# A change to a kernel

A Trainium2 kernel in raw Bass. Each change is traced through the code before it is run; then its result is given, and at the end why.

## The inputs

From the reference program:

~~~python
kernel_name = 'mk_gnn_preln_d4_gnn_r32_c1ab6c'
~~~

The reference program's inputs, by name, type and shape:

~~~text
x: float32 [3125, 128]
src: int32 [103125]
dst: int32 [103125]
edge_type_8: int32 [103125]
L0_gnn_W_root: float32 [128, 128]
L0_gnn_W_rel: float32 [128, 128]
L0_gnn_b_rel: float32 [128]
L0_gnn_gamma: float32 [128]
L0_gnn_beta: float32 [128]
L1_gnn_W_self0: float32 [128, 128]
L1_gnn_W_neigh0: float32 [128, 128]
L1_gnn_b0: float32 [128]
L1_gnn_W_self1: float32 [128, 128]
L1_gnn_W_neigh1: float32 [128, 128]
L1_gnn_b1: float32 [128]
L2_gnn_W_src: float32 [128, 128]
L2_gnn_b_src: float32 [128]
L2_gnn_W_dst: float32 [128, 128]
L2_gnn_b_dst: float32 [128]
L2_gnn_att: float32 [8, 16]
L2_gnn_bias_out: float32 [128]
L2_gnn_ln_gamma: float32 [128]
L2_gnn_ln_beta: float32 [128]
L3_gnn_w1: float32 [8, 128, 128]
L3_gnn_sl1: float32 [128, 128]
L3_gnn_b1: float32 [128]
L3_gnn_w2: float32 [8, 128, 128]
L3_gnn_sl2: float32 [128, 128]
L3_gnn_b2: float32 [128]
~~~

## The kernel

This version passes the check below. Parts that the changes do not touch are left out, as marked.

~~~python
from contextlib import ExitStack
import concourse.bass as bass
from concourse import mybir
F32 = mybir.dt.float32
I32 = mybir.dt.int32
I16 = mybir.dt.int16
F16 = mybir.dt.float16
B16 = mybir.dt.bfloat16
ALU = mybir.AluOpType
ACT = mybir.ActivationFunctionType
AX = mybir.AxisListType
ENG = mybir.EngineType
P = 128
N = 3125
E = 103125
NT = -(-N // P)
NP = NT * P
LAST = N - (NT - 1) * P
ET = -(-E // P)
U = 13
IT = ET // U
PARTS = ((0, 3), (3, 6), (6, 9), (9, 11), (11, U))
W = 4096 + P
PAIRS = 33
PW = PAIRS * P
PIECES = 2 * ET
PT = U
RING = 3
SEG = 4 * P
R = 8
HEADS = 8
HD = P // HEADS
RW = P + HEADS
NCH = 8
CH = NP // NCH
EPS = 1e-5
BIG = 1e30
STRIDE = 512 - P
BANKS = 8
LAST_TILE = [(E - N + STRIDE * (j + 1) - 1) // P for j in range(BANKS - 1)] + [ET - 1]
LASTFIRST = NP - P
HI = NT
WD = 4
CELLS = HI * WD
KT = 7
STEPS_OF = 19
SLOTS = STEPS_OF + 1
EPOCHS = 84
MOMENTS_FROM, VARIANCE_AT, ROOT_AT, SHIFT_AT, RELU_FROM = 16, 42, 44, 48, 54
STEPS = EPOCHS * STEPS_OF
QUARTER = STEPS // 4
GROUP = 4
WORDS = SLOTS // 2
FEW = 8
WINDOWS = EPOCHS // GROUP
SPANNED = GROUP * STEPS_OF + 1
CHUNK = 112
CHUNKS = 7
DST = CHUNK * WD
BLOCKS = CHUNK * CHUNKS
assert (WINDOWS - 1) * GROUP * STEPS_OF - (ET - 1) >= CHUNK and GROUP * (4 + KT) <= RELU_FROM and RELU_FROM + NT <= EPOCHS
assert EPOCHS % GROUP == 0 and STEPS % 4 == 0 and STEPS >= ET + BLOCKS - 1 and KT * P >= BLOCKS
BEGUN = ((0, 4), (0, KT), (0, KT), (0, KT))
HELD = ((0, 4), (0, KT), (0, KT), (3, KT))
SIGNED = 4
MIDDLE = N // 2
assert QUARTER <= 4 * P and 3 * QUARTER - (BLOCKS - 1) >= 3 * P and BLOCKS * WD - (BLOCKS - 1) > N - ET and MIDDLE < 1567
assert BLOCKS * WD >= N and SLOTS % 4 == 0 and SLOTS // 4 * CELLS <= 512
assert PIECES <= PT * P and N + ET + P - 1 <= PW and ET % U == 0 and ET * P >= E and CH * 4 <= 2048
class Lane:
    def __init__(self, eng, sem):
        self.eng, self.sem, self.n = eng, sem, 0
    def after(self, *marks):
        if self.n:
            self.eng.wait_ge(self.sem, self.n)
        for sem, n in marks:
            self.eng.wait_ge(sem, n)
        return self.eng
    def need(self, *marks):
        for sem, n in marks:
            self.eng.wait_ge(sem, n)
        return self.eng
    def did(self, ins):
        ins.then_inc(self.sem, 1)
        self.n += 1
        return (self.sem, self.n)
    def now(self):
        return (self.sem, self.n)
class Dma:
    def __init__(self, sem):
        self.sem, self.n = sem, 0
    def did(self, ins):
        ins.then_inc(self.sem, 16)
        self.n += 16
        return (self.sem, self.n)
    def now(self):
        return (self.sem, self.n)
def build(nc, a, out):
    with ExitStack() as ctx:
        def sem(name):
            return ctx.enter_context(nc.semaphore(name))
        def sb(name, shape, dt=F32):
            return ctx.enter_context(nc.sbuf_tensor(name, shape, dt))
        V = Lane(nc.vector, sem("s_dve"))
        A = Lane(nc.scalar, sem("s_act"))
        T = Lane(nc.tensor, sem("s_pe"))
        G = Lane(nc.gpsimd, sem("s_pool"))
# ... lines 108 to 111 left out
        START = 16
# ... lines 113 to 117 left out
        X = sb("X", [P, NT, P])
        H = sb("H", [P, NT, P])
        trio = sb("trio", [P, 3 * NP])
        HT = trio[:, 0:NP]
# ... lines 122 to 124 left out
        pairs = trio[:, 0:PW]
        srcs = sb("srcs", [P, ET + U], I32)
        relidx = sb("relidx", [P, ET + U], I32)
        rel = sb("rel", [P, ET + U])
        d0 = sb("d0", [P, ET + U + 1], I32)
        d0row = sb("d0row", [1, IT + 1, 16], I32)
        offrow = sb("offrow", [1, IT + 1, 16], I32)
        pairrow = sb("pairrow", [1, IT + 1, 16], I32)
        pieceidx = sb("piece_column", [P, PT], I32)
        pieced = sb("piece_dst", [P, PT], I32)
        paircol = sb("pair_column", [P, PAIRS])
        below = {n: sb("tiles_" + n, [P, PAIRS]) for n in ("begun", "ended")}
        pairrel = sb("pair_node", [P, PAIRS])
        attw = sb("att_product", [P, P])
        pairoff = sb("pair_place", [1, PAIRS], I32)
        iota_i = sb("iota_i", [P, P], I32)
        iota = sb("iota", [P, P])
        ident = sb("ident", [P, P])
        ones = sb("ones", [P, P])
        zeros = sb("zeros", [P, 512], F16)
        Wt = {n: sb("w_" + n, [P, P]) for n in ("L0_rel", "L0_root", "L1_s0", "L1_n0", "L1_s1", "L1_n1",
                                                "L3_sl1", "L3_sl2")}
        wrel = sb("wrel", [P, R, P])
        bcol = {n: sb("c_" + n, [P, 1]) for n in ("L0_b_rel", "L0_gamma", "L0_beta",
                                                    "L3_b1", "L3_b2")}
        bfull = {n: sb("f_" + n, [P, P]) for n in ("L1_b0", "L1_b1", "L2_bias_out",
                                                   "L2_ln_gamma", "L2_ln_beta", "L2_att")}
        w_sd = sb("w_sd", [P, 2 * RW])
        b_sd = sb("b_sd", [P, 2 * RW])
        st = {n: sb("st_" + n, [P, NT]) for n in ("sum", "var", "sd", "rstd", "diff", "shift")}
        halves_of = sb("tile_moments", [P, NT, 6])
        spare = sb("table_spare", [P, 1])
        bn = {n: sb("bn_" + n, [P, 1]) for n in ("sd", "rstd", "scale", "shift")}
        bn_chunks, bn_all = sb("bn_moments", [P, NCH, 6]), sb("bn_mean_var", [P, 2])
        sums = ctx.enter_context(nc.psum_tensor("sums", [P, BANKS * 512], F32))
        pb = [sums[:, i * 512:(i + 1) * 512] for i in range(BANKS)]
        bank = sums[:, :].rearrange("p (j c) -> p j c", c=512)
        def dram(name, shape, dt=F32):
            return nc.dram_tensor(name, shape, dt, kind="Internal").ap()
        adj = dram("adj", [P, (KT * P + SPANNED) * CELLS])
        xs_t, xd_t = dram("xs_t", [NP, RW]), dram("xd_t", [W, RW])
        rel_t = [dram(f"rel_table{j}", [R * NP, P]) for j in (0, 1)]
        rel_tile = dram("rel_tile", [KT * P, P], F16)
        reg_row = dram("reg_row", [1, EPOCHS * WORDS], I32)
        step_row = dram("step_row", [1, STEPS + 1 + EPOCHS], F16)
        seg_tile = dram("seg_tile", [KT * P, SEG])
        piece_t = dram("piece_t", [HEADS, PT * P // 2, 4])
        scale_t = dram("scale_t", [PW, HEADS])
        s_in = Dma(sem("s_in"))
        s_x = Dma(sem("s_x"))
        s_par = Dma(sem("s_par"))
        mz = V.did(V.after().memset(X[:, NT - 1, :], 0.0))
        V.did(V.after().memset(srcs[:, ET:ET + U], 0))
        V.did(V.after().memset(rel[:, ET:ET + U], 0.0))
        V.did(V.after().memset(relidx[:, ET:ET + U], 0))
        d0z = V.did(V.after().memset(d0[:, ET:ET + U + 1], 0))
        V.did(V.after().memset(zeros[:, :], 0.0))
        onz = V.did(V.after().memset(ones[:, :], 1.0))
        dense = ExitStack()
        def tmp(stack, name, shape, dt=F32):
            return stack.enter_context(nc.sbuf_tensor(name, shape, dt))
        ground = ExitStack()
        arena = tmp(ground, "chunk_and_window", [P, CHUNK * CELLS])
        los = tmp(dense, "edge_lo", [P, EPOCHS, STEPS_OF], F16)
        cells = tmp(dense, "edge_cell", [P, EPOCHS, SLOTS], F16)
        iota_lo = tmp(dense, "iota_lo", [P, P, STEPS_OF], F16)
        iota_cell = tmp(dense, "iota_cell", [P, CELLS, 2], F16)
        stepwords = tmp(dense, "step_words", [EPOCHS, 16], I32)
        steprow = stepwords[:, :].bitcast(I16)
        dstf = invdeg[:, 4 * P:(4 + KT) * P].rearrange("p (k e) -> p k e", e=P)
        relf = invdeg[:, (4 + KT) * P:(4 + 2 * KT) * P].bitcast(F16)[:, 0:KT * P].rearrange("p (k e) -> p k e", e=P)
        twice = invdeg[:, (4 + 2 * KT) * P:(4 + 3 * KT) * P].rearrange("p (k e) -> p k e", e=P)
        seg = H[:, :, :].rearrange("p t d -> p (t d)")[:, 0:KT * 3 * P].rearrange("p (k a e) -> p k a e", k=KT, a=3)
        regrow = tmp(dense, "regrow", [1, EPOCHS * WORDS], I32)
        epochrow = tmp(dense, "epochrow", [1, WINDOWS, 16], I32)
        windowrow = tmp(dense, "windowrow", [1, WINDOWS], I32)
        early = ExitStack()
        srow = arena[:, 0:KT * P].bitcast(I32).rearrange("p (k e) -> p k e", e=P)
        lower = arena[:, KT * P:KT * P + KT * ET // 2].bitcast(B16)
        past = arena[:, 3720:3720 + KT * STEPS // 2].bitcast(F16).rearrange("p (k s) -> p k s", s=STEPS)
        iota_si = arena[:, 3720 + KT * STEPS // 2:3720 + KT * STEPS // 2 + STEPS].bitcast(I32)
        drow = tmp(early, "dst_rows", [P, KT, P], I32)
        dlast = tmp(early, "dst_last", [P, ET], I32)
        hi_i = tmp(early, "hi_i", [P, KT, P], I32)
        digits = tmp(early, "digits", [P, 3, KT, P], F16)
        at_tile = past
        ones16 = tmp(early, "ones16", [P, P], F16)
# ... lines 212 to 220 left out
        starts = tmp(early, "block_starts", [P, KT])
        bs = tmp(early, "step_block", [2, STEPS + 1 + EPOCHS], F16)
        offsets = tmp(early, "offsets", [2, 2])
        offset_rows = tmp(early, "offset_rows", [2, 2, P], F16)
        far = iota_si[:, :].bitcast(F32)
        b0 = tmp(early, "epoch_block", [1, EPOCHS])
        joint = tmp(early, "epoch_steps", [EPOCHS, SLOTS], F16)
        jr, turns = tmp(early, "step_slot", [EPOCHS, STEPS_OF]), tmp(early, "slot_bank", [EPOCHS, STEPS_OF])
        s_tabin, s_dlast, s_raw = Dma(sem("s_tabin")), Dma(sem("s_dst_last")), Dma(sem("s_raw_weights"))
        s_rowed, s_joint = Dma(sem("s_step_rows")), Dma(sem("s_epoch_firsts"))
# ... lines 231 to 255 left out
        def quarter(j):
            return slice(j * QUARTER, (j + 1) * QUARTER)
        V.did(V.after().memset(cells[:, :, STEPS_OF:SLOTS], 0.0))
        V.did(V.after(pio).tensor_copy(pid[:, :], pid_i[:, :]))
        V.did(V.after().tensor_scalar(first_d[:, :], pid[:, :], float(WD), None, ALU.mult))
# ... lines 261 to 300 left out
        for j, (lo, hi) in enumerate(BEGUN):
# ... lines 302 to 312 left out
        based = A.did(A.after().activation(
            bs[0:1, STEPS + 1:STEPS + 1 + EPOCHS].rearrange("p (w g) -> p w g", g=GROUP),
            bs[0:1, 0:STEPS].rearrange("p (w k) -> p w k", k=GROUP * STEPS_OF)[:, :, 0:1].to_broadcast([1, WINDOWS, GROUP]),
            ACT.Copy))
# ... lines 317 to 320 left out
        s_joint.did(nc.sync.dma_start(joint[:, 0:STEPS_OF],
                                      step_row[0:1, 0:STEPS].rearrange("a (e k) -> (a e) k", k=STEPS_OF)))
        s_joint.did(nc.sync.dma_start(joint[:, STEPS_OF:SLOTS],
                                      step_row[0:1, STEPS:STEPS + EPOCHS].rearrange("a (e k) -> (a e) k", k=1)))
        s_par.did(nc.sync.dma_start(wrel[:, :, :], a["L3_gnn_w1"].rearrange("r d e -> d r e")))
        for n, k in (("L0_b_rel", "L0_gnn_b_rel"), ("L0_gamma", "L0_gnn_gamma"), ("L0_beta", "L0_gnn_beta"),
# ... lines 327 to 341 left out
        def tiles_of_steps(j):
            lo, hi = HELD[j]
            V.did(V.need(bsd[j]).scalar_tensor_tensor(out=ts[:, quarter(j)], in0=pb[j][:, 0:QUARTER], scalar=-1.0,
                                                          in1=iota_s[:, quarter(j)], op0=ALU.add, op1=ALU.subtract))
            V.after()
            for k in range(lo, hi):
                m = V.did(nc.vector.tensor_scalar(at_tile[:, k, quarter(j)], ts[:, quarter(j)], minus_pid[:, k:k + 1], None,
                                                  ALU.is_equal))
            return m
# ... lines 351 to 356 left out
        def look(b, j, plane, offset=None):
            lo, hi = HELD[j]
            for k in range(lo, hi):
                m = nc.tensor.matmul(pb[b][:, 0:QUARTER], digits[:, plane, k, :], at_tile[:, k, quarter(j)],
                                     start=(k == lo), stop=(k == hi - 1 and offset is None))
            if offset is not None:
                m = nc.tensor.matmul(pb[b][:, 0:QUARTER], offset_rows[:, offset, :], bs[:, quarter(j)], start=False, stop=True)
            return T.did(m)
        def cells_of_quarter(j):
            return V.did(V.need(spread[j], placed_c[j]).scalar_tensor_tensor(
                out=cells[:, 21 * j:21 * j + 21, 0:STEPS_OF], in0=far[:, quarter(j)].rearrange("p (e k) -> p e k", k=STEPS_OF),
                scalar=WD * WD / 4.0, in1=pb[j][:, 0:QUARTER].rearrange("p (e k) -> p e k", k=STEPS_OF),
                op0=ALU.is_lt, op1=ALU.mult))
        ehot_n, estep_n, ebuilt_n, eout_n = sem("s_epoch_hots"), sem("s_epoch_steps"), sem("s_epoch_built"), sem("s_epoch_out")
        LO, CELL = P * STEPS_OF // 2, SLOTS * CELLS // 2
        hot_lo = [t[:, 0:LO].bitcast(F16).rearrange("p (l k) -> p l k", k=STEPS_OF) for t in (B1T, HT)]
        hot_cell = [t[:, LO:LO + CELL].bitcast(F16).rearrange("p (g c k) -> p g c k", c=CELLS, k=2) for t in (B1T, HT)]
        def compare_epoch(e):
            nc.vector.tensor_tensor(hot_lo[e % 2][:, :, :], iota_lo[:, :, :],
                                    los[:, e, :].unsqueeze(1).to_broadcast([P, P, STEPS_OF]), ALU.is_equal)
            couples = cells[:, e, :].rearrange("p (g k) -> p g k", k=2)
            nc.vector.tensor_tensor(hot_cell[e % 2][:, :, :, :],
                                    iota_cell[:, :, :].unsqueeze(1).to_broadcast([P, SLOTS // 2, CELLS, 2]),
                                    couples.unsqueeze(2).to_broadcast([P, SLOTS // 2, CELLS, 2]),
                                    ALU.is_equal).then_inc(ehot_n, 1)
        placed_d, placed_c, spread, lod, celled = [], [], [], [], []
        for j in range(4):
            T.need(found[j], centred)
            if j > 1:
                T.need(lod[j - 2], spread[j - 2])
            placed_d.append(look(4 + j, j, 1, 0))
            T.need(both, bsd[j])
            placed_c.append(look(j, j, 2, 1))
            T.need(within)
            if j > 1:
                T.need(celled[j - 2])
            looked = look((6, 7, 4, 5)[j], j, 0)
            A.need(placed_d[j])
            spread.append(A.did(nc.scalar.activation(far[:, quarter(j)], pb[4 + j][:, 0:QUARTER], ACT.Square,
                                                     bias=centre[:, 0:1])))
            A.need(looked)
            lod.append(A.did(nc.scalar.activation(los[:, 21 * j:21 * j + 21, :].rearrange("p e k -> p (e k)"),
                                                  pb[(6, 7, 4, 5)[j]][:, 0:QUARTER], ACT.Copy)))
            celled.append(cells_of_quarter(j))
            if j == 0:
                V.after(lod[0])
                compare_epoch(0)
            if j == 1:
                A.did(nc.scalar.activation(dstf[:, :, :], drow[:, :, :], ACT.Copy))
                copied = A.did(nc.scalar.activation(twice, twice.bitcast(I32), ACT.Copy))
                V.need(s_joint.now())
                V.did(nc.vector.tensor_scalar(jr[:, :], joint[:, 0:STEPS_OF], joint[:, 0:1], None, ALU.subtract))
                V.did(nc.vector.tensor_scalar(steprow[:, STEPS_OF:SLOTS], joint[:, 0:1], joint[:, STEPS_OF:SLOTS],
                                              float(CELLS), ALU.subtract, ALU.mult))
                V.did(V.after().tensor_scalar(turns[:, :], jr[:, :], float(SLOTS // 4), None, ALU.is_ge))
                for q in (2, 3):
                    V.did(V.after().scalar_tensor_tensor(out=turns[:, :], in0=jr[:, :], scalar=float(q * SLOTS // 4),
                                                         in1=turns[:, :], op0=ALU.is_ge, op1=ALU.add))
                V.did(V.after().tensor_scalar(jr[:, :], jr[:, :], float(CELLS), None, ALU.mult))
                stepped = V.did(V.after().scalar_tensor_tensor(
                    out=steprow[:, 0:STEPS_OF], in0=turns[:, :], scalar=float(512 - SLOTS // 4 * CELLS), in1=jr[:, :],
                    op0=ALU.mult, op1=ALU.add))
                b0w = b0[:, :].rearrange("p (w g) -> p w g", g=GROUP)
                V.did(nc.vector.tensor_scalar(b0[:, :], steps_of[:, :, 0], -1.0, float(CELLS), ALU.add, ALU.mult))
                V.did(V.after().tensor_copy(windowrow[:, :], b0w[:, :, 0]))
                windowed = V.did(V.after().tensor_tensor(epochrow[0:1, :, 0:GROUP], b0w,
                                                         b0w[:, :, 0:1].to_broadcast([1, WINDOWS, GROUP]), ALU.subtract))
        s_regs = Dma(sem("s_register_row"))
        nc.sync.wait_ge(*stepped)
        regged = s_regs.did(nc.sync.dma_start(reg_row.rearrange("a (e k) -> (a e) k", k=WORDS), stepwords[:, 0:WORDS]))
        nc.sync.wait_ge(*regged)
        regged = s_regs.did(nc.sync.dma_start(regrow[:, :], reg_row))
        T.need(idn, s_raw.now(), lod[2])
        for j, n in enumerate(raw):
            tw = T.did(nc.tensor.transpose(pb[4][:, j * P:(j + 1) * P], wraw[n], ident[:, :]))
        A.need(tw)
        for j, n in enumerate(raw):
            A.did(nc.scalar.activation(Wt[n][:, :], pb[4][:, j * P:(j + 1) * P], ACT.Copy))
        wt_ready = A.now()
        last_evac = {b: wt_ready for b in (4, 5, 6, 7)}
        rot = [0]
        def groups(per_bank=4):
            for g in range(0, NT, per_bank):
                b = 4 + rot[0] % 4
                rot[0] += 1
                yield b, list(range(g, min(g + per_bank, NT)))
        def turn(src_tiles, evac, *marks):
            T.need(*marks)
            for b, tiles in groups():
                T.need(last_evac[b])
                for j, t in enumerate(tiles):
                    m = T.did(nc.tensor.transpose(pb[b][:, j * P:(j + 1) * P], src_tiles(t), ident[:, :]))
                last_evac[b] = evac(pb[b][:, 0:len(tiles) * P], tiles, m)
        def product(terms, evac, *marks, per_bank=4, width=P):
            T.need(*marks)
            for b, tiles in groups(per_bank):
                T.need(last_evac[b])
                w = width
                for j, t in enumerate(tiles):
                    for n, (lhs, rhs) in enumerate(terms):
                        m = nc.tensor.matmul(pb[b][:, j * w:(j + 1) * w], lhs[:, t * P:(t + 1) * P], rhs,
                                             start=(n == 0), stop=(n == len(terms) - 1))
                    m = T.did(m)
                last_evac[b] = evac(pb[b][:, 0:len(tiles) * w], tiles, m)
        def tiles_of(arr, tiles):
            return arr[:, tiles[0]:tiles[-1] + 1, :].rearrange("p t d -> p (t d)")
        def cols_of(arr, tiles):
            return arr[:, tiles[0] * P:(tiles[-1] + 1) * P]
        def to(dst, view, func=ACT.Copy):
            def evac(ps, tiles, m):
                A.need(m)
                return A.did(nc.scalar.activation(view(dst, tiles), ps, func))
            return evac
        def add_to_x(ps, tiles, m):
            V.after(m)
            xv = tiles_of(X, tiles)
            return V.did(nc.vector.tensor_tensor(xv, xv, ps, ALU.add))
        def plus_row(dst, row, then=None):
            def evac(ps, tiles, m):
                V.after(m)
                w = row.shape[1]
                rb = row[:, :].unsqueeze(1).to_broadcast([P, len(tiles), w])
                m = V.did(nc.vector.tensor_tensor(dst[:, tiles[0]:tiles[-1] + 1, :],
                                                  ps.rearrange("p (t d) -> p t d", d=w), rb, ALU.add))
                return then(tiles, m) if then else m
            return evac
        def plus_own(ps, tiles, m):
            V.after(m)
            m = V.did(nc.vector.tensor_tensor(tiles_of(H, tiles), ps, tiles_of(B1, tiles), ALU.add))
            A.did(A.after(m).activation(tiles_of(H, tiles), tiles_of(H, tiles), ACT.Relu))
            return m
        def tile_moments(src, tiles):
            V.after()
            for t in tiles:
                m = V.did(nc.vector.bn_stats(halves_of[:, t, :], src[:, t, :]))
            return m
        def table_of(function):
            A.did(nc.scalar.activation(spare[:, :], ones[:, 0:1], function))
        def rows_variance(lo, hi):
            (me, se), (mo, so) = ((halves_of[:, lo:hi, j], halves_of[:, lo:hi, j + 1]) for j in (1, 4))
            twice_mean, diff, var = (st[n][:, lo:hi] for n in ("sum", "diff", "var"))
            V.did(V.after().tensor_tensor(diff, me, mo, ALU.subtract))
            V.did(nc.vector.tensor_tensor(var, se, so, ALU.add))
            V.did(nc.vector.tensor_tensor(twice_mean, me, mo, ALU.add))
            V.did(V.after().scalar_tensor_tensor(out=diff, in0=diff, scalar=P / 4.0, in1=diff, op0=ALU.mult, op1=ALU.mult))
            V.did(V.after().tensor_tensor(var, var, diff, ALU.add))
            return V.did(V.after().tensor_scalar(var, var, 1.0 / P, EPS, ALU.mult, ALU.add))
        def rows_shift(lo, hi, *marks):
            V.did(V.after(*marks).reciprocal(st["rstd"][:, lo:hi], st["sd"][:, lo:hi]))
            return V.did(V.after().scalar_tensor_tensor(out=st["shift"][:, lo:hi], in0=st["sum"][:, lo:hi], scalar=-0.5,
                                                        in1=st["rstd"][:, lo:hi], op0=ALU.mult, op1=ALU.mult))
        def join_moments(lo, hi):
            m = rows_variance(lo, hi)
            m = A.did(A.after(m).activation(st["sd"][:, lo:hi], st["var"][:, lo:hi], ACT.Sqrt))
            return rows_shift(lo, hi, m)
        def relu_tiles(tiles):
            for t in tiles:
                m = A.did(nc.scalar.activation(H[:, t, :], X[:, t, :], ACT.Relu, bias=st["shift"][:, t:t + 1],
                                               scale=st["rstd"][:, t:t + 1]))
            return m
        def turn_tiles(tiles, m, on_vector=True):
# ... lines 518 to 522 left out
            if on_vector:
                V.need(m)
                last_evac[b] = V.did(nc.vector.tensor_copy(cols_of(HT, tiles), pb[b][:, 0:len(tiles) * P]))
            else:
                A.need(m)
                last_evac[b] = A.did(nc.scalar.activation(cols_of(HT, tiles), pb[b][:, 0:len(tiles) * P], ACT.Copy))
            return last_evac[b]
        def relu_and_turn(lo, hi, joined):
            A.need(joined)
            for g in range(lo, hi, 4):
                tiles = list(range(g, min(g + 4, hi)))
                m = turn_tiles(tiles, relu_tiles(tiles))
            return m
        s_tab = Dma(sem("s_tab"))
        def slot(t):
            return (rows if t % (2 * U) < U else win)[:, t % U, :]
        def slot_sem(t):
            return (s_row if t % (2 * U) < U else s_odd)[t % U]
        def round_hots(i):
            return (hot, pbc)[i % 2]
        def zeros_into_banks(start, stop):
            for j in range(BANKS):
                w = 1 if stop else 512
                m = nc.tensor.matmul(pb[j][:, 0:w], zeros[:, 0:P], zeros[:, 0:w], start=start, stop=stop)
            return T.did(m)
        def clear_banks():
            T.need(A.now(), V.now())
            return zeros_into_banks(start=True, stop=False)
# ... lines 551 to 553 left out
            def gather_rows_of_tiles():
                nc.gpsimd.wait_ge(*tabled)
                nc.gpsimd.wait_ge(*ready)
                for t in range(ET):
                    nc.gpsimd.wait_ge(summed_n, summed0 + max(0, t - 2 * U + 1))
                    nc.gpsimd.indirect_dma_start(
                        slot(t), None, table[:, :],
                        bass.IndirectOffsetOnAxis(ap=index[:, t:t + 1], axis=0)).then_inc(slot_sem(t), 16)
            def compare_rounds():
                nc.vector.wait_ge(summed_n, summed0)
                for i in range(IT):
                    if i > 1:
                        nc.vector.wait_ge(summed_n, summed0 + (i - 1) * U)
                    for k in range(U):
                        t = i * U + k
                        made = nc.vector.tensor_scalar(round_hots(i)[:, k, :], iota[:, :], rel[:, t:t + 1], None,
                                                       ALU.is_equal)
                    made.then_inc(hots_n, 1)
            def places(i):
                return nc.values_load_multi_w_load_instructions(
                    offrow[0:1, i, 0:U], engines=(ENG.PE,), min_val=0, max_val=BANKS * 512 - P,
                    skip_runtime_bounds_check_because="clamped on the chip")[1]
# ... lines 576 to 599 left out
        def own_into_banks(w):
            clear_banks()
            for j in range(BANKS):
                lo = j * STRIDE
                n = STRIDE if j < BANKS - 1 else 512
                nc.tensor.matmul(pb[j][:, 0:n], Wt[w][:, :], HT[:, lo:lo + n], start=False, stop=False)
        def fold_bank(j, dst, relu=False, **bias):
            lo, own = j * STRIDE, P if j else 0
            end = STRIDE if j < BANKS - 1 else 512
            plain = ACT.Identity if bias else ACT.Copy
            m = A.did(nc.scalar.activation(dst[:, lo + own:lo + end], pb[j][:, own:end], ACT.Relu if relu else plain, **bias))
            if j < BANKS - 1:
                m = A.did(nc.scalar.activation(dst[:, lo + STRIDE:lo + 512], pb[j][:, STRIDE:512], plain, **bias))
# ... lines 613 to 618 left out
        def tiles_of_bank(j):
            return list(range(3 * j, 3 * j + 3 if j < BANKS - 1 else NT))
        def turn_bank(j, src, folded, add):
            T.need(folded[j])
            tiles = tiles_of_bank(j)
            for i, t in enumerate(tiles):
                m = T.did(nc.tensor.transpose(pb[j][:, i * P:(i + 1) * P], src[:, t * P:(t + 1) * P], ident[:, :]))
            last_evac[j] = add(pb[j][:, 0:len(tiles) * P], tiles, m)
            return tiles
        early.close()
        build = ExitStack()
        filled = [tmp(build, "adj_window", [P, SPANNED * CELLS]), arena[:, 0:SPANNED * CELLS]]
        G.need(V.now(), T.now(), A.now())
        wiped = [G.did(nc.gpsimd.memset(filled[j][:, SLOTS * CELLS * (1 - j):], 0.0)) for j in (0, 1)]
        G.need(copied)
        G.did(G.after().memset(seg[:, :, 1, 0:1], 1.0))
        G.did(G.after().tensor_tensor(seg[:, :, 1, 1:P], dstf[:, :, 1:P], dstf[:, :, 0:P - 1], ALU.subtract))
        G.did(G.after().tensor_scalar(seg[:, :, 0, :], seg[:, :, 1, :], 1.0, -BIG, ALU.min, ALU.mult))
        G.did(G.after().tensor_scalar(seg[:, :, 1, :], seg[:, :, 1, :], 1.0, -1.0, ALU.min, ALU.mult))
        G.did(G.after().tensor_scalar(seg[:, :, 2, :], seg[:, :, 1, :], 1.0, None, ALU.add))
        G.did(G.after().memset(seg[:, :, 1, P - 1:P], -BIG))
        G.did(G.after().tensor_copy(seg[:, :, 1, 0:P - 1], seg[:, :, 0, 1:P]))
        G.did(G.after().tensor_tensor(twice, twice, dstf, ALU.subtract))
        G.did(G.after().tensor_scalar(twice, twice, 1.0, 1.0, ALU.min, ALU.add))
        relled = G.did(G.after().tensor_tensor(relf, dstf[:, :, :],
                                               dstf[:, :, 0:1].to_broadcast([P, KT, P]), ALU.subtract))
        s_seg = Dma(sem("s_segments"))
        s_adj = sem("s_adj_stored")
        root_n = sem("s_first_root")
        s_held = [Dma(sem("s_chunk0")), Dma(sem("s_chunk1"))]
        held = [None, arena[:, :].rearrange("p (b h w) -> p b h w", h=HI, w=WD)]
        first_norm = {}
        def compare_epochs():
            V.after(lod[3])
            for e in range(1, EPOCHS):
                if e == MOMENTS_FROM:
                    V.need(s_x.now())
                if e > 1:
                    nc.vector.wait_ge(estep_n, e - 1)
                compare_epoch(e)
                if MOMENTS_FROM <= e < MOMENTS_FROM + NT:
                    tile_moments(X, [e - MOMENTS_FROM])
                if e == VARIANCE_AT:
                    first_norm["variance"] = rows_variance(0, NT)
                if e == SHIFT_AT:
                    first_norm["shift"] = rows_shift(0, NT, (root_n, 1))
        def places_of(e, lo, hi):
            row = regrow[:, :].bitcast(I16)[0:1, e * SLOTS + lo:e * SLOTS + hi] if e else steprow[0:1, lo:hi]
            place = nc.values_load_multi_w_load_instructions(
                row, engines=(ENG.PE,), min_val=0, max_val=(SPANNED - 1) * CELLS,
                skip_runtime_bounds_check_because="made on the chip from counts")[1]
            return [nc.s_assert_within(v, 0, 2048 - CELLS, skip_runtime_bounds_check_because="made on the chip")
                    for v in place[:STEPS_OF - lo]] + list(place[STEPS_OF - lo:])
        def count_edges():
            T.need(stepped)
            place = {0: places_of(0, 0, SLOTS)}
            T.need(celled[3], A.now())
            for e in range(EPOCHS):
                half = sums[:, (e % 2) * 2048:(e % 2 + 1) * 2048]
                if e > 1:
                    nc.tensor.wait_ge(eout_n, e - 1)
                for j in range(4):
                    nc.tensor.matmul(half[:, j * 512:j * 512 + SLOTS // 4 * CELLS], zeros[:, 0:P],
                                     zeros[:, 0:SLOTS // 4 * CELLS], start=True, stop=False)
                nc.tensor.wait_ge(ehot_n, e + 1)
                places = place.pop(e)
                for k in range(STEPS_OF):
                    if e % GROUP == 2 and k == FEW:
                        places = places + places_of(e, FEW, SLOTS)
                    m = nc.tensor.matmul(half[:, bass.ds(places[k], CELLS)], hot_lo[e % 2][:, :, k], hot_cell[e % 2][:, k // 2, :, k % 2],
                                         start=False, stop=False)
                m.then_inc(estep_n, 1)
                for j in range(1 if e else 0, 4):
                    m = nc.tensor.matmul(half[:, j * 512:j * 512 + 1], zeros[:, 0:P], zeros[:, 0:1], start=False, stop=True)
                if e == 0:
                    T.need(regged)
                    place.update({1: places_of(1, 0, SLOTS), 2: places_of(2, 0, FEW)})
                if e % GROUP == 2:
                    place[e + 1] = places_of(e + 1, 0, SLOTS)
                if e:
                    nc.tensor.wait_ge(eout_n, e)
                    m = nc.tensor.matmul(half[:, 0:CELLS], ident[:, :],
                                     filled[(e - 1) // GROUP % 2][:, bass.ds(places[STEPS_OF], CELLS)],
                                     start=False, stop=True)
                m.then_inc(ebuilt_n, 1)
                if e + 1 < EPOCHS and e % GROUP == GROUP - 1:
                    place.update((n, places_of(n, 0, SLOTS)) for n in (e + 1, e + 2))
                    place[e + 3] = places_of(e + 3, 0, FEW)
        def move_out():
            A.need(windowed, celled[3])
            for w in range(WINDOWS):
                at = nc.values_load_multi_w_load_instructions(
                    epochrow[0:1, w, 0:GROUP], engines=(ENG.Activation,), min_val=0,
                    max_val=(SPANNED - SLOTS) * CELLS, skip_runtime_bounds_check_because="made on the chip from counts")[1]
                if w == 1:
                    nc.scalar.wait_ge(*wiped[1])
                elif w:
                    nc.scalar.wait_ge(s_adj, 16 * (w - 1))
                for g in range(GROUP):
# ... lines 718 to 723 left out
                    nc.scalar.activation(
                        filled[w % 2][:, bass.ds(at[g], SLOTS * CELLS)].rearrange("p (a c) -> p a c", a=4),
                        bank[:, (e % 2) * 4:(e % 2) * 4 + 4, 0:SLOTS // 4 * CELLS], ACT.Copy).then_inc(eout_n, 1)
                    if e == ROOT_AT:
                        A.need(first_norm["variance"])
# ... lines 729 to 752 left out
        def load_chunk(c, b, *marks):
            for mark in marks:
                nc.sync.wait_ge(*mark)
            s_held[b].did(nc.sync.dma_start(held[b][:, :, :, :].rearrange("p b h w -> p (b h w)"),
                                            adj[:, c * CHUNK * CELLS:(c + 1) * CHUNK * CELLS]))
# ... lines 758 to 760 left out
        move_out()
        T.need((ebuilt_n, EPOCHS), (eout_n, EPOCHS))
        A.need((eout_n, EPOCHS))
        V.need((estep_n, EPOCHS), (eout_n, EPOCHS))
        build.close()
        dense.close()
        dense = ExitStack()
        AT = tmp(dense, "sumsT", [P, NP])
        held[0] = tmp(dense, "adj_chunk", [P, CHUNK, HI, WD])
        dsum = B1T[:, NP - DST:NP].rearrange("p (b w) -> p b w", w=WD)
        nc.sync.wait_ge(s_adj, 16 * WINDOWS)
        nc.sync.wait_ge(eout_n, EPOCHS)
        nc.sync.wait_ge(ehot_n, EPOCHS)
        nc.sync.wait_ge(ebuilt_n, EPOCHS)
        A.need(s_seg.now())
        def aggregate(order, first, tables, drained, evict, beside=None, after=None):
            for n, c in enumerate(order):
# ... lines 778 to 783 left out
                m = T.did(m)
                extra = beside(c, b) if beside else m
                if n + 2 < len(order):
                    load_chunk(order[n + 2], b, m, extra)
# ... lines 788 to 791 left out
        def dst_of(t, c):
            return t[:, c * DST:(c + 1) * DST]
        def keep(c, ps, m):
            A.need(m)
            return A.did(nc.scalar.activation(dst_of(AT, c), ps, ACT.Copy))
        def keep_mean(c, ps, m):
            V.need(m)
            return V.did(nc.vector.tensor_tensor(dst_of(AT, c), ps, dst_of(invdeg, c), ALU.mult))
# ... lines 800 to 849 left out
        def places_of(place, firsts):
            V.did(V.after().tensor_scalar(place, firsts, float(STRIDE), None, ALU.is_ge))
            for j in range(2, BANKS):
                V.did(V.after().scalar_tensor_tensor(out=place, in0=firsts, scalar=float(j * STRIDE),
                                                     in1=place, op0=ALU.is_ge, op1=ALU.add))
            V.did(V.after().scalar_tensor_tensor(out=place, in0=place, scalar=float(P),
                                                 in1=firsts, op0=ALU.mult, op1=ALU.add))
            return V.did(V.after().tensor_scalar(place, place, float(BANKS * 512 - P), None, ALU.min))
        def count_tiles(n, g):
            compare = ALU.is_le if n == "begun" else ALU.is_lt
            V.did(V.after().tensor_tensor(under, edge_of[n].unsqueeze(1).to_broadcast([P, 3, ET]),
                                          paircol[:, 3 * g:3 * g + 3].unsqueeze(2).to_broadcast([P, 3, ET]), compare))
            V.did(V.after().tensor_reduce(below[n][:, 3 * g:3 * g + 3], under, AX.X, ALU.add))
        def while_first(n):
            if n == 0:
                index_work()
            elif n < 6:
                count_tiles("begun", 2 * n - 2)
                count_tiles("begun", 2 * n - 1)
        def while_second(n):
            if n == 0:
                count_tiles("begun", 10)
                count_tiles("ended", 10)
            elif n < 6:
                count_tiles("ended", 2 * n - 2)
                count_tiles("ended", 2 * n - 1)
# ... lines 876 to 893 left out
        V.did(V.after().scalar_tensor_tensor(out=bn["shift"][:, :], in0=mean, scalar=-1.0, in1=bn["scale"][:, :],
                                             op0=ALU.mult, op1=ALU.mult))
# ... lines 896 to 899 left out
        for b, tiles in groups():
# ... lines 901 to 907 left out
            if tiles[-1] in (15, NT - 1):
                joined.append(join_moments(0 if tiles[-1] == 15 else 16, tiles[-1] + 1))
        V.need(T.now())
        relu_and_turn(0, 16, joined[0])
# ... lines 912 to 925 left out
        for lo, n in ((0, P), (P, P), (2 * P, PW * HEADS // P - 2 * P)):
# ... lines 927 to 935 left out
        def products(tiles, neighbours, own):
            b = 4 + rot[0] % 4
            rot[0] += 1
            T.need(last_evac[b])
            for j, t in enumerate(tiles):
                nc.tensor.matmul(pb[b][:, j * P:(j + 1) * P], AT[:, t * P:(t + 1) * P], Wt[neighbours][:, :],
                                 start=True, stop=False)
                m = T.did(nc.tensor.matmul(pb[b][:, j * P:(j + 1) * P], HT[:, t * P:(t + 1) * P], Wt[own][:, :],
                                           start=False, stop=True))
            return b, m
# ... lines 946 to 961 left out
        def next_rows(tiles, mark):
            T.need(mark)
            b, m = products(tiles, "L1_n1", "L1_s1")
            last_evac[b] = add_to_x(pb[b][:, 0:len(tiles) * P], tiles, m)
            tile_moments(X, tiles)
        def second_products(n):
            kept.append(V.now())
            while_second(n)
            if n:
                next_rows(summed_tiles[n - 1], kept[n - 1])
# ... lines 972 to 981 left out
        HOTS = (RING + 2) * U * RW
# ... lines 983 to 990 left out
        KH = U * HEADS
# ... lines 992 to 1007 left out
        local, peak, share, weight, before, behind = (tmp(attend, "piece_" + n, [KH, P]) for n in (
            "local", "peak", "share", "weight", "before", "behind"))
# ... lines 1010 to 1015 left out
        def node_rows(tiles, turned):
            T.need(turned)
            for t in tiles:
                b = t % 4
                T.need(*([last_row[b]] if b in last_row else []))
                m = T.did(nc.tensor.matmul(pb[b][:, 0:2 * RW], HT[:, t * P:(t + 1) * P], w_sd[:, :], start=True, stop=True))
                last_row[b] = m = plus_row(both, b_sd)(pb[b][:, 0:2 * RW], [t], m)
# ... lines 1023 to 1048 left out
        V.did(V.after().scalar_tensor_tensor(out=pairrel[:, :], in0=pairrel[:, :], scalar=1.0, in1=whole[:, :],
                                             op0=ALU.add, op1=ALU.mult))
# ... lines 1051 to 1061 left out
        KEPT = (512 - P) // U
        QUART = U * P // 4
        spread = pb[1][:, 0:QUART]
        rel_halves = rel_tile[0:ET, :].rearrange("t e -> (t e)").rearrange("(q w) -> q w", w=2 * QUART)
        def rel_columns(r):
            n = min(KEPT, IT - r) * U
            return nc.scalar.activation(pb[0][:, 0:n], rel[:, r * U:r * U + n], ACT.Copy)
# ... lines 1069 to 1081 left out
        STORED = (0, 16, 32, 48, 56, IT)
        NPARTS = len(PARTS)
        def gather_round_rows():
            nc.gpsimd.wait_ge(*tables_stored)
            for r in range(IT):
                if r >= RING:
                    nc.gpsimd.wait_ge(msg_n, r - RING + 1)
                for c, (lo, hi) in enumerate(PARTS):
                    for k in range(lo, hi):
                        t = r * U + k
                        nc.gpsimd.indirect_dma_start(
                            rows[r % RING][:, k * RW:(k + 1) * RW], None, xs_t[:, :],
                            bass.IndirectOffsetOnAxis(ap=srcs[:, t:t + 1], axis=0)).then_inc(s_rows[r % RING][c], 16)
# ... lines 1095 to 1109 left out
        def store_ends(lo, hi):
            nc.sync.wait_ge(alpha_n, hi)
            for h in range(HEADS):
                s_ends.did(nc.sync.dma_start(piece_t[h, lo * U:hi * U, :].rearrange("(i k) s -> k i s", k=U),
                                             ends[h * U:(h + 1) * U, lo:hi, :]))
        def feed_rounds():
            nc.sync.wait_ge(*s_seg.now())
            nc.sync.wait_ge(*tables_stored)
            for r in range(IT):
                load_round(r)
                if r - 1 in STORED[1:-1]:
                    store_ends(STORED[STORED.index(r - 1) - 1], r - 1)
            store_ends(STORED[-2], IT)
# ... lines 1123 to 1138 left out
        def turn_alphas(r):
            nc.tensor.wait_ge(alpha_n, r + 1)
            nc.tensor.transpose(pb[4][:, P:P + KH], alpha[:, :], ident[0:KH, 0:KH]).then_inc(bt_n, 1)
        def spread_rels(r, j):
            q = 2 * r + j // 2
            if j % 2 == 0:
                nc.tensor.wait_ge(s_relrow[q % 3], 16 * (q // 3 + 1))
            if r or j:
                nc.tensor.wait_ge(hotT_n, 4 * r + j)
            nc.tensor.matmul(spread, onerow[:, :], relrow[:, q % 3, j % 2 * QUART:(j % 2 + 1) * QUART],
                             start=True, stop=True).then_inc(spread_n, 1)
        def spread_flags(r):
            nc.tensor.wait_ge(s_flag[r % 2], 16 * (r // 2 + 1))
            nc.tensor.matmul(pb[5][0:KH, 0:SEG], heads[:, :, :].rearrange("k h j -> k (h j)"), flags[:, r % 2, :],
                             start=True, stop=True).then_inc(flag_n, 1)
        def turn_logits(r):
            nc.tensor.wait_ge(lg_n, NPARTS * (r + 1))
            nc.tensor.matmul(pb[4][0:KH, 0:P], line[:, :], ident[:, :], start=True, stop=False)
            nc.tensor.matmul(pb[4][0:KH, 0:P], lgs[:, :], ident[:, :], start=False, stop=True).then_inc(lt_n, 1)
# ... lines 1158 to 1194 left out
        def sum_messages(r, c):
            q = NPARTS * r + c
            if c == 0:
                nc.tensor.wait_ge(hot_n, r + 1)
                nc.tensor.wait_ge(msg_n, r + 1)
            if q > 1:
                nc.tensor.wait_ge(out_n, (q - 2) // NPARTS * U + PARTS[(q - 2) % NPARTS][1])
            lo, hi = PARTS[c]
            for k in range(lo, hi):
                m = nc.tensor.matmul(pb[6 + q % 2][:, (k - lo) * P:(k - lo + 1) * P], msg[:, k * P:(k + 1) * P],
                                     hot[r % 2][:, k * P:(k + 1) * P], start=True, stop=True)
            m.then_inc(num_n, 1)
        def positive_part(r, c):
            lo, hi = PARTS[c]
            q = NPARTS * r + c
            nc.scalar.wait_ge(edge_n, q + 1)
            if r:
                nc.scalar.wait_ge(lg_n, q - NPARTS + 1)
            ev = pb[2 + q % 2][:, 0:(hi - lo) * RW].rearrange("p (k d) -> p k d", d=RW)
            nc.scalar.activation(line[:, :].rearrange("p (h k) -> p k h", k=U)[:, lo:hi, :], ev[:, :, P:RW], ACT.Copy)
            nc.scalar.activation(rl[:, c, 0:(hi - lo) * P].rearrange("p (k d) -> p k d", d=P), ev[:, :, 0:P],
                                 ACT.Relu, scale=0.8).then_inc(rl_n, 1)
        def put_sums(r, c, at):
            lo, hi = PARTS[c]
            q = NPARTS * r + c
            nc.scalar.wait_ge(num_n, q + 1)
            for k in range(lo, hi):
                if r or k:
                    nc.scalar.wait_ge(out_n, r * U + k)
                nc.scalar.activation(pairs[:, bass.ds(at[k], P)], pb[6 + q % 2][:, (k - lo) * P:(k - lo + 1) * P],
                                     ACT.Copy).then_inc(out_n, 1)
# ... lines 1226 to 1258 left out
        def turned_hots(r, j):
            nc.vector.wait_ge(spread_n, 4 * r + j + 1)
            if r > 1 and j == 0:
                nc.vector.wait_ge(edge_n, NPARTS * (r - 1))
            nc.vector.tensor_scalar(hotT[r % 2][:, j * QUART:(j + 1) * QUART], spread, paircol[:, 0:1], None,
                                    ALU.is_equal).then_inc(hotT_n, 1)
# ... lines 1265 to 1277 left out
        def messages(r):
            nc.vector.wait_ge(bt_n, r + 1)
            av = pb[4][:, P:P + KH].rearrange("p (h k) -> p k h", k=U).unsqueeze(3).to_broadcast([P, U, HEADS, HD])
            nc.vector.tensor_tensor(msg.rearrange("p (k h c) -> p k h c", h=HEADS, c=HD),
                                    rows[r % RING].rearrange("p (k d) -> p k d", d=RW)[:, :, 0:P]
                                    .rearrange("p k (h c) -> p k h c", c=HD),
                                    av, ALU.mult).then_inc(msg_n, 1)
# ... lines 1285 to 1321 left out
        def weigh_rounds():
# ... lines 1323 to 1331 left out
            V.did(nc.vector.memset(single[:, :], 1.0))
            for row, edge in ((peakrow, -BIG), (sumrow, 0.0)):
                V.did(nc.vector.memset(row[:, :, :], edge))
            V.did(V.after().tensor_scalar(begins[:, :], keeps[:, :], 1.0, BIG, ALU.subtract, ALU.mult))
            V.did(nc.vector.tensor_scalar(finishes[:, :], lasts[:, :], 1.0, BIG, ALU.subtract, ALU.mult))
# ... lines 1337 to 1362 left out
        def halves(v):
            return v[:, :].rearrange("q (t s) -> q t s", s=2)
        def to_rows(b, columns):
            for n, col in enumerate(columns):
                m = nc.tensor.transpose(pb[b][0:1, n * KH:(n + 1) * KH], col, ident[0:KH, 0:KH])
            return T.did(m)
        def to_columns(b, row):
            nc.tensor.transpose(pb[b][0:KH, 256:257], row[0:1, 0, 0:KH], ident[0:1, 0:1])
            return T.did(nc.tensor.transpose(pb[b][0:KH, 257:258], row[0:1, 1, 2:KH + 2], ident[0:1, 0:1]))
        def chunk_rows(b, row, link, edge, op0, op1):
            V.did(nc.vector.tensor_tensor_scan(row[0:1, 0, 1:KH + 1], link[0:1, 0, :], pb[b][0:1, 0:KH], edge, op0, op1))
            return V.did(nc.vector.tensor_tensor_scan(row[0:1, 1, 1:KH + 1][:, back], link[0:1, 1, :][:, back],
                                                      pb[b][0:1, KH:2 * KH][:, back], edge, op0, op1))
        T.need((hot_n, IT), (alpha_n, IT))
# ... lines 1377 to 1413 left out
        def by_head(v):
            return v.rearrange("p (h j) -> p h j", h=HEADS)
# ... lines 1416 to 1421 left out
        for g in range(0, PAIRS, 4):
            js = range(g, min(g + 4, PAIRS))
            b = g // 4 % 4
            T.need(*([praw_in[b]] if b in praw_in else []))
            for j in js:
                p = nc.tensor.transpose(pb[b][:, (j - g) * P:(j - g + 1) * P], pairs[:, j * P:(j + 1) * P], ident[:, :])
# ... lines 1428 to 1461 left out
        def add_to_h(ps, tiles, m):
            V.after(m)
            hv = tiles_of(H, tiles)
            return V.did(nc.vector.tensor_tensor(hv, hv, ps, ALU.add))
# ... lines 1466 to 1475 left out
        def normed_rows(tiles):
            for t in tiles:
                m = A.did(nc.scalar.activation(H[:, t, :], H[:, t, :], ACT.Identity, bias=st["shift"][:, t:t + 1],
                                               scale=st["rstd"][:, t:t + 1]))
            return m
        def gamma_and_beta(tiles, normed):
            hv = H[:, tiles[0]:tiles[-1] + 1, :]
            gamma, beta = (bfull[n][:, :].unsqueeze(1).to_broadcast([P, len(tiles), P])
                           for n in ("L2_ln_gamma", "L2_ln_beta"))
            m = V.did(V.need(normed).tensor_tensor(hv, hv, gamma, ALU.mult))
            return G.did(G.need(m).tensor_tensor(hv, hv, beta, ALU.add))
        def plus_gelu(tiles, gelued):
            xv = tiles_of(X, tiles)
            V.did(V.need(gelued).tensor_tensor(xv, xv, tiles_of(H, tiles), ALU.add))
            tile_moments(X, tiles)
# ... lines 1491 to 1503 left out
        def scaled_rows(tiles):
            V.after()
            for t in tiles:
                m = V.did(nc.vector.tensor_scalar(H[:, t, :], X[:, t, :], st["rstd"][:, t:t + 1], st["shift"][:, t:t + 1],
                                                  ALU.mult, ALU.add))
            return m
        def relu_columns(n):
            b = 4 + n % 4
            T.need(scaled[n], last_evac[b])
            for j, t in enumerate(fours[n]):
                m = T.did(nc.tensor.transpose(pb[b][:, j * P:(j + 1) * P], H[:, t, :], ident[:, :]))
            A.need(m)
            last_evac[b] = A.did(nc.scalar.activation(cols_of(HT, fours[n]), pb[b][:, 0:len(fours[n]) * P], ACT.Relu))
            turned.append(last_evac[b])
# ... lines 1518 to 1522 left out
        def columns_turned(t):
            T.need(turned[t // 4])
            if t % 4 == 0 and t // 4 + 2 < len(fours):
                relu_columns(t // 4 + 2)
                if t // 4 + 3 < len(fours):
                    scaled.append(scaled_rows(fours[t // 4 + 3]))
# ... lines 1529 to 1535 left out
        def table_rows(t, table, pair):
            sl = t % len(stage)
            for half in (0, 1):
# ... lines 1539 to 1544 left out
                if half == 0:
                    A.need(m, s_rt[sl].now())
                    last_evac[b] = ma = A.did(nc.scalar.activation(dst, pb[b][:, :], ACT.Copy))
                else:
                    V.need(m, s_rt[sl].now())
                    last_evac[b] = mv = V.did(nc.vector.tensor_copy(dst, pb[b][:, :]))
# ... lines 1551 to 1553 left out
        def tables_ready():
            for s in s_rt[1:]:
                nc.gpsimd.wait_ge(*s.now())
            return s_rt[0].now()
# ... lines 1558 to 1567 left out
        def second_tables(j, closed, summed):
            A.need(closed, summed)
            V.need(summed)
            folded.append(fold_bank(j, HT, relu=True, bias=bcol["L3_b1"][:, 0:1]))
            if j < 4:
                last_evac[j] = folded[j]
            if j == 1:
                T.need(w2)
            for i in {0: (), BANKS - 1: (j - 1, j)}.get(j, (j - 1,)):
                T.need(folded[i])
                for t in tiles_of_bank(i):
                    table_rows(t, rel_t[1], 0 if t < 9 else t % 2)
        sum_in_banks(rel_t[0], relidx, ready, second_tables)
        ready = tables_ready()
# ... lines 1582 to 1584 left out
        def last_rows(j, closed, summed):
            A.need(closed, summed)
            V.need(summed)
            ended.append(fold_bank(j, B1T, relu=True, bias=bcol["L3_b2"][:, 0:1]))
            for i in {0: (), BANKS - 1: (j - 1, j)}.get(j, (j - 1,)):
                turn_bank(i, B1T, ended, add_to_x)
                if i in (2, 5, 7):
                    lo, hi = {2: (0, 9), 5: (9, 18), 7: (18, NT - 1)}[i]
                    nc.sync.wait_ge(*last_evac[i])
                    s_out.did(nc.sync.dma_start(out[lo * P:hi * P, :].rearrange("(t p) d -> p t d", p=P), X[:, lo:hi, :]))
# ... lines 1595 to 1597 left out
def kernel(**inputs):
# ... lines 1599 to 1607 left out
    def by_tile(v, fill):
        return np.concatenate([v, np.full((KT * P - ET) * P, fill, v.dtype)]).reshape(KT, P, P).transpose(1, 0, 2)
    pieces = np.stack([dst[::P], dst[P - 1::P]], axis=1).reshape(PIECES)
    runs = np.concatenate([end, pieces, np.full(PT * P - PIECES, N, dst.dtype), end])
    arrays = {
# ... lines 1613 to 1616 left out
        "piece_dst": np.tile(np.stack([runs[j * P:j * P + P + 2] for j in range(PT)]), (HEADS, 1)),
# ... lines 1618 to 1624 left out
    aps = {n: nc.dram_tensor("in_" + n, v.shape, mybir.dt.from_np(v.dtype), kind="ExternalInput").ap()
           for n, v in arrays.items()}
    out = nc.dram_tensor("out", (N, P), F32, kind="ExternalOutput").ap()
# ... lines 1628 to 1631 left out
~~~

## The check

Each version is built for the chip and then run in the instruction-level simulator with its race detector on. The run must end, and the outputs must be finite and agree with the reference within bounds. A version can fail by a data race, a semaphore race, a deadlock, NaN or inf, wrong values, a read of memory that it has not written, or a refusal by the build. The simulator fills memory that was never written with NaN and refuses most reads of bytes that still belong to an earlier tile. The race detector takes semaphore waits and drains, with what follows from them, as order. Queue order serves between TensorE's matmuls and transposes, except in the row-tile case below; on another engine it does not order a compute instruction's write after an earlier compute instruction's read, whatever the distance. It also counts as data races, when nothing orders them, two engines on one PSUM bank and 32-partition quadrant, reads included; two matmuls from different row tiles of one tiling mode into one bank and quadrant; and two Pool instructions in which different Q7 cores both read or both write the same 16 partitions, the cores being counted from each operand's start partition. A wait on an engine's compute instruction covers its earlier compute instructions. Most reads of SBUF or PSUM bytes last written under another tensor's name are refused, padding included.

## Change 1, to the kernel above

~~~diff
--- before.py
+++ after.py
@@ -50,7 +50,7 @@
 STEPS = EPOCHS * STEPS_OF
 QUARTER = STEPS // 4
 GROUP = 4
-WORDS = SLOTS // 2
+WORDS = 12
 FEW = 8
 WINDOWS = EPOCHS // GROUP
 SPANNED = GROUP * STEPS_OF + 1
@@ -663,7 +663,7 @@
                 if e == SHIFT_AT:
                     first_norm["shift"] = rows_shift(0, NT, (root_n, 1))
         def places_of(e, lo, hi):
-            row = regrow[:, :].bitcast(I16)[0:1, e * SLOTS + lo:e * SLOTS + hi] if e else steprow[0:1, lo:hi]
+            row = regrow[:, :].bitcast(I16)[0:1, 2 * e * WORDS + lo:2 * e * WORDS + hi] if e else steprow[0:1, lo:hi]
             place = nc.values_load_multi_w_load_instructions(
                 row, engines=(ENG.PE,), min_val=0, max_val=(SPANNED - 1) * CELLS,
                 skip_runtime_bounds_check_because="made on the chip from counts")[1]
~~~

### Trace

1. The diff, hunk by hunk.
- Hunk 1: `WORDS` goes from `SLOTS // 2` = 10 to 12. It touches the shapes of `reg_row` (DRAM, `[1, EPOCHS * WORDS]`) and `regrow` (SBUF, same shape), and the two DMAs on `s_regs`, the first of which reads `stepwords[:, 0:WORDS]`.
- Hunk 2: in `places_of` the int16 pitch per epoch in `regrow` goes from `SLOTS` = 20 to `2 * WORDS` = 24. The `e == 0` branch on `steprow` is unchanged.

2. Shapes. `reg_row` and `regrow` grow from 840 to 84 × 12 = 1008 int32, that is from 3360 to 4032 bytes. The growth is 672 bytes per partition, and the SBUF total cannot be formed from the printed lines. The destination `reg_row.rearrange("a (e k) -> (a e) k", k=WORDS)` is [84, 12], and the source `stepwords[:, 0:12]` is [84, 12], inside `[EPOCHS, 16]`. Both are int32, so the sync queue does no cast. The second DMA copies [1, 1008] to [1, 1008]. The shapes agree.

3. Indices of hunk 2. Row e of `stepwords` lands at words 12e to 12e+11, which are int16 elements 24e to 24e+23.
- e = 1, `places_of(1, 0, SLOTS)`: elements 24 to 43, row 1's elements 0 to 19.
- e = 2, `(0, FEW)`: 48 to 55; later `(FEW, SLOTS)`: 56 to 67.
- e = 42, `(FEW, SLOTS)`: 1016 to 1027, with the row starting at 1008.
- e = 83, loaded at e = 82 by `place[e + 1] = places_of(e + 1, 0, SLOTS)`: 1992 to 2011, below 2016.
Every register load gets the same value as before, and none touches elements 20 to 23 of a row. The arithmetic result is unaffected by the padding.

4. Who writes the bytes that the widened DMA reads? `stepwords = tmp(dense, "step_words", [EPOCHS, 16], I32)` has 64 bytes per partition, and `steprow = stepwords[:, :].bitcast(I16)` views them as 32 elements. The printed writers are:
- `tensor_scalar(steprow[:, STEPS_OF:SLOTS], ...)`: element 19, bytes 38 and 39.
- `stepped = ... out=steprow[:, 0:STEPS_OF]`: elements 0 to 18, bytes 0 to 37.
Together they cover bytes 0 to 39, exactly the ten words that the old DMA read. The new DMA reads bytes 0 to 47 on 84 partitions. Words 10 and 11 (bytes 40 to 47) have no printed writer.

5. Does a memset cover them? The printed memsets before this point name `X`, `srcs`, `rel`, `relidx`, `d0`, `zeros`, `ones` and `cells[:, :, STEPS_OF:SLOTS]`. None names `stepwords` or `steprow`. Lines 212 to 220, 231 to 255, 261 to 300, 302 to 312, 317 to 320, 327 to 341 and 351 to 356 are left out between the allocation and the DMA, so a writer there cannot be seen; the old code needed only ten words. On the printed lines the eight bytes per partition are unwritten when `dma_start(reg_row..., stepwords[:, 0:WORDS])` reads them.

6. What do those bytes hold? `stepwords` is allocated in the first `dense` stack, before `early`, and no stack has been closed yet: `early.close()` comes later. So no earlier tensor owned that space, and the bytes are never-written memory, not another tensor's data. The check lists a read of memory not written as a failure. The fill there is NaN, which the DMA would carry as int32 bits into `reg_row` and `regrow` words 12e+10 and 12e+11. By step 3 nothing consumes those words, so NaN cannot reach an output. The only exposure is the read itself, and it happens on every schedule.

7. Ordering. `nc.sync.wait_ge(*stepped)` precedes the first DMA; a wait on `stepped` covers the earlier vector write of element 19. `nc.sync.wait_ge(*regged)` at 16 separates the two DMAs, as the Trainium skill's page "DMA: Bandwidth & Descriptors" requires when one DMA reads what another wrote. `T.need(regged)` at 32 precedes `places_of(1, ...)`. These waits cover the widened DMAs and no count changes, so the two DMAs bring no new race on these tensors and no deadlock.

8. Moved addresses. The larger `regrow` shifts `epochrow`, `windowrow`, the `early` tensors and `adj_window` by about 672 bytes. `adj_window` reuses `early` space behind `G.need(V.now(), T.now(), A.now())`; `filled[0]` is wiped from column 2000 on, and epoch 0 (`at[0]` = 0) writes columns 0 to 1999. The second `dense` tensors start at that stack's base, which lies before `regrow`. Their first accesses are partly left out.

9. Weighing. Indices, shapes and semaphores close. The one certain fault on the printed lines is the first `s_regs` DMA reading words 10 and 11 of `stepwords`, which nothing writes. A refusal for SBUF space is possible but cannot be summed and the growth is small. A pass would need the read to be tolerated or an unseen writer. The forecast is a failure by a read of unwritten memory at that DMA.

Verdict before the run: it reads memory that it has not written, or goes out of bounds (chance of passing: 22 in 100).

### Result

The version read memory that it had not written, or went out of bounds.

~~~text
RuntimeError: Attempt to read data for sbuf tensor step_words (id: 70) accessed memory that's partially uninitialized
~~~

## Trying a fix

Steps 4 to 6 found this fault: the message's `step_words` is `stepwords`, whose words 10 and 11 the first `s_regs` DMA reads unwritten. The padding needs a value before `stepped`; narrowing the DMA would leave the same gap in `reg_row` for the second DMA.

~~~diff
--- before.py
+++ after.py
@@ -257,4 +257,5 @@
             return slice(j * QUARTER, (j + 1) * QUARTER)
         V.did(V.after().memset(cells[:, :, STEPS_OF:SLOTS], 0.0))
+        V.did(V.after().memset(stepwords[:, SLOTS // 2:WORDS], 0))
         V.did(V.after(pio).tensor_copy(pid[:, :], pid_i[:, :]))
         V.did(V.after().tensor_scalar(first_d[:, :], pid[:, :], float(WD), None, ALU.mult))
~~~

The memset fills words 10 and 11 on all 84 rows, disjoint from elements 0 to 19. It precedes `stepped` on the vector lane, so the existing wait covers it, and both DMAs then read written words. Later lane counts rise by one together. The run got as far as a read, so space likely suffices. The remaining risk is a hidden fault from the moved addresses or a left-out line that fixes a count. Chance of passing: 92 in 100.

The patched version passed the check.

The run confirms that giving words 10 and 11 of `stepwords` a value before the first `s_regs` DMA clears the refusal, and it showed no second fault from the moved addresses; the patched version was not run on a chip. The patch removes the unwritten read and keeps the pitch of 12 whole, for one more vector memset. By the code, nothing consumes the two words, so the memset changes no result and serves only to satisfy the check. The other place to mend is the pair of `s_regs` DMAs, if both are narrowed to ten words per row.

## Why change 1 failed

The rule comes from the check: a DMA's read of SBUF memory that was never written is refused whether or not the value is used. In the original kernel `WORDS = SLOTS // 2` matched the written extent exactly. By the code, a chip would not be harmed (not run): `places_of` loads at most element `2 * e * WORDS + 19` of `regrow`'s int16 view, so the stale words travel to `regrow` and are not consumed.

The trace in hindsight. Step 4 decided it. Step 5 rested on left-out lines holding no writer of words 10 and 11; the message bears that out. Step 9 left open that an unused, unwritten read might be tolerated; the message shows it is refused. The space doubt of steps 2 and 9 is settled, since the build gave a program that ran. Step 8 rested on left-out lines; the patched version keeps the same `regrow` size, so the shifted addresses passed there.

To carry over. When a constant that serves both as row pitch and as a DMA's slice width is raised for padding, count the bytes that the producers write per row against the bytes each DMA in the chain now reads; padding that no one consumes is still read by the DMA that copies it.
